# A change to a kernel

A Trainium2 kernel in Tile for eight cores. Each change is traced through the code before it is run; then its result is given, and at the end why.

## The inputs

From the reference program:

~~~python
kernel_name = 'mk_adj_resnorm_d2_adj_r2_9f2fad'
~~~

The reference program's inputs, by name, type and shape, before any split over the cores:

~~~text
x: bfloat16 [64, 128, 128]
adj: bfloat16 [64, 128, 128]
L0_gnn_W1: bfloat16 [128, 64]
L0_gnn_b1: bfloat16 [128]
L0_gnn_W2: bfloat16 [128, 128]
L0_gnn_b2: bfloat16 [128]
L0_gnn_Wa: bfloat16 [128, 128]
L0_gnn_Wd1: bfloat16 [128, 128]
L0_gnn_bd1: bfloat16 [128]
L0_gnn_Wd2: bfloat16 [128, 128]
L0_gnn_bd2: bfloat16 [128]
L1_gnn_weight: bfloat16 [128, 128]
L1_gnn_bias: bfloat16 [128]
~~~

## The kernel

This version passes the check below.

~~~python
import math
from contextlib import ExitStack
from concourse import mybir, bass
F32 = mybir.dt.float32
BF = mybir.dt.bfloat16
AF = mybir.ActivationFunctionType
OP = mybir.AluOpType
ET = mybir.EngineType
LN2 = math.log(2.0)
NB = 8
EPS = 1e-5
ORDER = [0, 1, 2, 3, 8, 4, 5, 6, 7]
POOL_S = {0, 1, 2, 3, 4, 5, 6}
ACT_EV = {1, 3, 5}
def input_shard_spec():
    ax = ("core_a", "core_b", "hbm")
    return {"x": (ax, None, None), "adj": (ax, None, None)}
def kernel(tc, ins, outs):
    nc = tc.nc
    out = outs[0]
    with ExitStack() as st:
        cst = st.enter_context(tc.sbuf_pool(name="cst", bufs=1))
        wk = st.enter_context(tc.sbuf_pool(name="wk", bufs=3))
        pbig = st.enter_context(tc.psum_pool(name="pbig", bufs=3))
        py = st.enter_context(tc.psum_pool(name="py", bufs=1))
        st.enter_context(tc.manual_schedule(engines={ET.PE, ET.Activation, ET.DVE, ET.Pool}))
        V, A, P, T = nc.vector, nc.scalar, nc.gpsimd, nc.tensor
        def big(dt=F32, n=1024):
            return pbig.tile([128, n], dt, name="big", tag="big")
        def bank(h, name, dt=F32):
            return py.tile([128, 512 if dt == F32 else 1024], dt, name=name, tag=f"y{h}")
        def con(shape, dt, name):
            return cst.tile(shape, dt, name=name)
        def vcopy(o, i):
            V.tensor_copy(out=o, in_=i)
        def acopy(o, i):
            A.activation(out=o, in_=i, func=AF.Copy)
        An = con([128, NB, 128], BF, "An")
        Xn = con([128, NB, 128], BF, "Xn")
        w1d = con([128, 128], BF, "w1d")
        w2n = con([128, 128], BF, "w2n")
        wan = con([128, 128], BF, "wan")
        wd1n = con([128, 128], BF, "wd1n")
        wd2n = con([128, 128], BF, "wd2n")
        WL = con([128, 128], BF, "WL")
        b1 = con([128, 1], BF, "b1")
        bd1 = con([128, 1], BF, "bd1")
        b2r = con([128, 128], BF, "b2r")
        bd2r = con([128, 128], BF, "bd2r")
        blr = con([128, 128], BF, "blr")
        S_, C_ = nc.sync.dma_start, nc.scalar.dma_start
        S_(out=An[:, 0:4, :], in_=ins["adj"][0:4].rearrange("b n m -> n b m"))
        C_(out=An[:, 4:8, :], in_=ins["adj"][4:8].rearrange("b n m -> n b m"))
        S_(out=w1d[:, 0:64], in_=ins["L0_gnn_W1"][:, :])
        C_(out=w2n[:], in_=ins["L0_gnn_W2"][:, :])
        S_(out=wan[:], in_=ins["L0_gnn_Wa"][:, :])
        C_(out=w1d[:, 64:128], in_=ins["L0_gnn_W1"][:, :])
        S_(out=Xn[:], in_=ins["x"][:, :, :].rearrange("b n m -> n b m"))
        C_(out=b2r[:], in_=ins["L0_gnn_b2"][:].partition_broadcast(128))
        S_(out=b1[:], in_=ins["L0_gnn_b1"][:].unsqueeze(1))
        S_(out=wd1n[:], in_=ins["L0_gnn_Wd1"][:, :])
        S_(out=wd2n[:], in_=ins["L0_gnn_Wd2"][:, :])
        S_(out=bd2r[:], in_=ins["L0_gnn_bd2"][:].partition_broadcast(128))
        S_(out=bd1[:], in_=ins["L0_gnn_bd1"][:].unsqueeze(1))
        S_(out=WL[:], in_=ins["L1_gnn_weight"][:, :])
        S_(out=blr[:], in_=ins["L1_gnn_bias"][:].partition_broadcast(128))
        A.preload_act_table(AF.Derivative_Erf)
        ones = con([128, 128], BF, "ones")
        P.memset(ones[:], 1.0)
        warm = bank(0, "warm")
        for _ in range(22):
            T.matmul(warm[:, 0:128], lhsT=ones[:], rhs=ones[:], start=True, stop=True)
        ident = con([128, 128], BF, "ident")
        P.affine_select(out=ident[:], in_=ones[:], compare_op=OP.is_equal, fill=0.0, base=0, pattern=[[-1, 128]], channel_multiplier=1)
        idd = con([128, 128, 2], BF, "idd")
        vcopy(idd[:], ident[:].unsqueeze(2).to_broadcast([128, 128, 2]))
        tri = con([128, 128], BF, "tri")
        P.affine_select(out=tri[:], in_=ones[:], compare_op=OP.is_gt, fill=0.0, base=0, pattern=[[1, 128]], channel_multiplier=-1)
        gi = con([128, 1], mybir.dt.int32, "gi")
        for h in range(2):
            P.iota(gi[64 * h:64 * h + 64, :], pattern=[[0, 1]], base=0, channel_multiplier=1)
        gb = con([128, 1], F32, "gb")
        V.tensor_scalar(out=gb[:], in0=gi[:], scalar1=-math.sqrt(0.5), scalar2=None, op0=OP.mult)
        gscale = math.sqrt(0.5) * 63.0 / 5.0
        iop = con([128, 2, 32], F32, "iop")
        P.memset(iop[:], -5.0)
        for h in range(2):
            P.iota(iop[:, h, 16 * h:16 * h + 16], pattern=[[1, 16]], base=1, channel_multiplier=0, allow_small_or_imprecise_dtypes=True)
        pid32 = con([128, 1], F32, "pid32")
        for h in range(4):
            P.iota(pid32[32 * h:32 * h + 32, :], pattern=[[0, 1]], base=0, channel_multiplier=1, allow_small_or_imprecise_dtypes=True)
        mhalf = con([128, NB], F32, "mhalf")
        P.memset(mhalf[:], -0.5)
        par = con([128, 2], F32, "par")
        V.tensor_scalar(out=par[:, 0:1], in0=pid32[:], scalar1=15.5, scalar2=None, op0=OP.is_lt)
        V.tensor_scalar(out=par[:, 1:2], in0=pid32[:], scalar1=15.5, scalar2=None, op0=OP.is_gt)
        NZ = con([128, NB, 128], BF, "NZ")
        AT2 = con([128, NB, 128, 2], BF, "AT2")
        A2d = con([128, NB, 128, 2], BF, "A2d")
        vals = con([128, NB + 1, 8], BF, "vals")
        vcmp = con([128, NB + 1, 8], BF, "vcmp")
        ov = con([128, NB], BF, "ov")
        k1 = con([128, NB], F32, "k1")
        Pm = con([128, NB, 32], BF, "Pm")
        WT = con([128, 5, 128], BF, "WT")
        W1T, W2T, WaT, Wd1T, Wd2T = (WT[:, k, :] for k in range(5))
        XT = con([128, NB, 128], BF, "XT")
        Wab = con([128, 128], BF, "Wab")
        b2c = con([128, 128], BF, "b2c")
        bd2c = con([128, 128], BF, "bd2c")
        rf = con([128, NB + 1, 128], BF, "rf")
        rb2 = con([128, NB, 128], BF, "rb2")
        G = {}
        def AT(b):
            return AT2[:, b, :, 0]
        def gauss_mm(grp):
            ep = big()
            for u, b in enumerate(grp):
                for q in range(4):
                    for hf in range(2):
                        lhs = vals[:, b, 4 * hf + q:4 * hf + q + 1].to_broadcast([128, 64])
                        T.matmul(ep[64 * hf:64 * hf + 64, 512 * u + 128 * q:512 * u + 128 * q + 128], lhsT=lhs, rhs=ident[:], start=True, stop=True)
            return ep
        def gauss_act(grp, ep):
            n = len(grp)
            g = con([128, 2, 512], BF, f"g{grp[0]}")
            A.activation(out=g[:, 0:n, :], in_=ep[:, 0:512 * n].rearrange("p (u n) -> p u n", u=n), func=AF.Derivative_Erf, bias=gb[:], scale=gscale)
            for u, b in enumerate(grp):
                G[b] = g[:, u, :]
        def gauss(grp):
            gauss_act(grp, gauss_mm(grp))
        def mkcmp(lo, hi):
            n = hi - lo
            eq = wk.tile([128, NB, 7], BF, name="eq")
            vcopy(vcmp[:, lo:hi, 0:1], vals[:, lo:hi, 0:1])
            V.tensor_tensor(out=eq[:, 0:n, :], in0=vals[:, lo:hi, 1:8], in1=vals[:, lo:hi, 0:7], op=OP.is_equal)
            V.scalar_tensor_tensor(out=vcmp[:, lo:hi, 1:8], in0=eq[:, 0:n, :], scalar=-1e30, in1=vals[:, lo:hi, 1:8], op0=OP.mult, op1=OP.add)
        Em, St, Ht, Mt = {}, {}, {}, {}
        def st_e(b):
            E = wk.tile([128, 4, 128, 2], BF, name="Em", bufs=5)
            src = AT2[:, b] if b < NB else Rc2[:]
            V.tensor_tensor(out=E[:], in0=src.unsqueeze(1).to_broadcast([128, 4, 128, 2]),
                            in1=vcmp[:, b, :].rearrange("p (a e) -> p a e", e=2).unsqueeze(2).to_broadcast([128, 4, 128, 2]), op=OP.is_equal)
            Em[b] = E
        def st_s(b):
            St[b] = []
            for e in range(1 if b < NB else 2):
                S = con([128, 4, 128, 2], BF, f"S{b}{e}")
                a2 = A2d[:, b] if b < NB else A2c[:, e]
                if b in POOL_S:
                    for sp in range(4):
                        P.tensor_tensor(out=S[:, sp], in0=Em[b][:, sp], in1=a2, op=OP.mult)
                else:
                    V.tensor_tensor(out=S[:], in0=Em[b][:], in1=a2.unsqueeze(1).to_broadcast([128, 4, 128, 2]), op=OP.mult)
                St[b].append(S)
        tvs = []
        for h in range(2):
            tp = big()
            for k in range(4):
                T.matmul(tp[:, 256 * k:256 * k + 256], lhsT=An[:, 4 * h + k, :], rhs=idd[:].rearrange("p a b -> p (a b)"), start=True, stop=True)
            tvs.append(tp[:].rearrange("p (b i e) -> p b i e", b=4, e=2))
        V.tensor_scalar(out=NZ[:], in0=An[:], scalar1=0.0, scalar2=None, op0=OP.not_equal)
        misc = bank(1, "misc")
        ct, cp, cp2, bp = misc[:, 0:128], misc[:, 128:256], misc[:, 256:384], misc[:, 384:512]
        for b in range(NB):
            T.matmul(ct[:, b:b + 1], lhsT=NZ[:, b, :], rhs=ones[:, 0:1], start=True, stop=True)
        wps = bank(0, "wps", BF)
        for k, src in enumerate((w1d, w2n, wan)):
            T.transpose(wps[:, 128 * k:128 * k + 128], src[:], ident[:])
        for k in range(4):
            V.max(out=vals[:, k, :], in_=tvs[0][:, k, :, 0])
        acopy(AT2[:, 0:4], tvs[0])
        e01 = gauss_mm([0, 1])
        V.tensor_scalar(out=ov[:], in0=ct[:, 0:NB], scalar1=8.5, scalar2=None, op0=OP.is_gt)
        T.matmul(ct[:, 8:16], lhsT=tri[:], rhs=ov[:], start=True, stop=True)
        for k in range(4):
            V.max(out=vals[:, 4 + k, :], in_=tvs[1][:, k, :, 0])
        acopy(AT2[:, 4:8], tvs[1])
        V.scalar_tensor_tensor(out=k1[:], in0=ct[:, 8:16], scalar=1.0, in1=ov[:], op0=OP.add, op1=OP.mult)
        gauss_act([0, 1], e01)
        gauss([2, 3])
        V.tensor_tensor(out=Pm[:].rearrange("p (a b) c -> p a b c", b=2), in0=iop[:].unsqueeze(1).to_broadcast([128, 4, 2, 32]),
                        in1=k1[:].rearrange("p (a b) -> p a b", b=2).unsqueeze(3).to_broadcast([128, 4, 2, 32]), op=OP.is_equal)
        for c in range(4):
            for e in range(2):
                T.matmul(cp[32 * c:32 * c + 32, :], lhsT=Pm[:, 2 * c + e, :], rhs=AT(2 * c + e), start=(e == 0), stop=(e == 1), skip_group_check=True)
        for b in range(NB):
            T.matmul(ct[:, 16 + b:17 + b], lhsT=AT(b), rhs=ones[:, 0:1], start=True, stop=True)
        mkcmp(0, NB)
        st_e(0)
        V.tensor_tensor(out=A2d[:, 0:2], in0=AT2[:, 0:2], in1=AT2[:, 0:2], op=OP.mult)
        st_s(0)
        vcopy(WT[:, 0:3, :], wps[:, 0:384].rearrange("p (b i) -> p b i", b=3))
        gauss([4, 5])
        xps = bank(0, "xps", BF)
        for b in range(NB):
            T.transpose(xps[:, 128 * b:128 * b + 128], Xn[:, b, :], ident[:])
        deg = con([128, NB], F32, "deg")
        nz = con([128, NB], F32, "nz")
        degs = con([128, NB], F32, "degs")
        dis = con([128, NB], F32, "dis")
        Ac = con([128, 128], BF, "Ac")
        v8 = con([128, 8], F32, "v8")
        Rc2 = con([128, 128, 2], BF, "Rc2")
        vcopy(Ac[:], cp)
        V.max(out=v8[:], in_=cp)
        V.tensor_scalar(out=deg[:], in0=ct[:, 16:16 + NB], scalar1=1.0, scalar2=None, op0=OP.add)
        acb = Ac[:].unsqueeze(2).to_broadcast([128, 128, 2])
        V.scalar_tensor_tensor(out=Rc2[:], in0=acb, scalar=v8[:, 7:8], in1=acb, op0=OP.is_lt, op1=OP.mult)
        V.tensor_scalar(out=nz[:], in0=deg[:], scalar1=0.0, scalar2=None, op0=OP.is_equal)
        V.max(out=vals[:, NB, :], in_=Rc2[:, :, 0])
        V.tensor_tensor(out=degs[:], in0=deg[:], in1=nz[:], op=OP.add)
        gauss([6, 7])
        st_e(1)
        mkcmp(NB, NB + 1)
        gauss([8])
        vcopy(XT[:], xps[:].rearrange("p (b i) -> p b i", b=NB))
        st_s(1)
        A.preload_act_table(AF.Softplus)
        b1f = con([128, 1], F32, "b1f")
        vcopy(b1f[:], b1[:])
        def st_h(b):
            g = G[b]
            hp = big()
            for hf in range(2):
                T.matmul(hp[:, 512 * hf:512 * hf + 512], lhsT=W1T[64 * hf:64 * hf + 64, :], rhs=g[64 * hf:64 * hf + 64, :], start=True, stop=True)
            h = wk.tile([128, 8, 128], BF, name="h")
            A.activation(out=h[:], in_=hp[:].rearrange("p (s n) -> p s n", s=8), func=AF.Softplus, bias=b1f[:], scale=math.sqrt(math.pi) / 2)
            Ht[b] = h
        rp = big()
        for b in range(NB):
            T.matmul(rp[:, 128 * b:128 * b + 128], lhsT=XT[:, b, :], rhs=WaT, start=True, stop=True)
        T.matmul(bp, lhsT=ones[:], rhs=W2T, start=True, stop=True)
        st_h(0)
        vcopy(rf[:, 0:NB, :], rp[:].rearrange("p (b i) -> p b i", b=NB))
        V.scalar_tensor_tensor(out=b2c[:], in0=bp, scalar=-LN2, in1=b2r[:], op0=OP.mult, op1=OP.add)
        V.tensor_tensor(out=A2d[:, 2:8], in0=AT2[:, 2:8], in1=AT2[:, 2:8], op=OP.mult)
        V.tensor_tensor(out=Wab[:], in0=WaT, in1=b2c[:], op=OP.mult)
        for c in range(4):
            for e in range(2):
                T.matmul(cp2[32 * c:32 * c + 32, :], lhsT=Pm[:, 2 * c + e, :], rhs=rf[:, 2 * c + e, :], start=(e == 0), stop=(e == 1), skip_group_check=True)
        st_e(2)
        st_s(2)
        rq = big()
        for b in range(NB):
            T.matmul(rq[:, 128 * b:128 * b + 128], lhsT=XT[:, b, :], rhs=Wab[:], start=True, stop=True)
        st_h(1)
        vcopy(rf[:, NB, :], cp2)
        vcopy(rb2[:], rq[:].rearrange("p (b i) -> p b i", b=NB))
        wq = bank(0, "wq", BF)
        for k, src in enumerate((wd1n, wd2n)):
            T.transpose(wq[:, 128 * k:128 * k + 128], src[:], ident[:])
        vcopy(WT[:, 3:5, :], wq[:, 0:256].rearrange("p (b i) -> p b i", b=2))
        bq = bank(1, "bq")
        T.matmul(bq[:, 0:128], lhsT=ones[:], rhs=Wd2T, start=True, stop=True)
        yT = []
        first = set()
        fen = con([1, 4], F32, "fen")
        A2c = con([128, 2, 128, 2], BF, "A2c")
        a2t = con([128, 128, 2], BF, "a2t")
        def ymm(b, lhsT, rhs):
            T.matmul(yT[b // 4][:, 128 * (b % 4):128 * (b % 4) + 128], lhsT=lhsT, rhs=rhs,
                     start=(b // 4) not in first, stop=True, skip_group_check=True)
            first.add(b // 4)
        def st_w(b):
            wp = big()
            for s in range(8):
                T.matmul(wp[:, 128 * s:128 * s + 128], lhsT=Ht[b][:, s, :], rhs=W2T, start=True, stop=True)
            m = wk.tile([128, 8, 128], BF, name="m")
            wv = wp[:].rearrange("p (s n) -> p s n", s=8)
            if b in ACT_EV:
                ws = wk.tile([128, 8, 128], BF, name="ws", bufs=2)
                acopy(ws[:], wv)
                wv = ws[:]
            V.tensor_tensor(out=m[:], in0=wv, in1=rf[:, b, :].unsqueeze(1).to_broadcast([128, 8, 128]), op=OP.mult)
            Mt[b] = m
        def st_y(b):
            m, Ss = Mt[b], St[b]
            if b < NB:
                ymm(b, rb2[:, b, :], A2d[:, b, :, 0])
                for s in range(8):
                    ymm(b, m[:, s, :], Ss[0][:, s // 2, :, s % 2])
            else:
                for c in (0, 2, 1, 3):
                    if c % 2:
                        vcopy(fen[:, c // 2:c // 2 + 1], yT[c // 2][0:1, 0:1])
                    sl = slice(32 * c, 32 * c + 32)
                    for e in range(2):
                        for s in range(8):
                            ymm(2 * c + e, m[sl, s, :], Ss[e][sl, s // 2, :, s % 2])
                for c in range(2):
                    vcopy(fen[:, 2 + c:3 + c], yT[c][0:1, 0:1])
        yS = con([128, NB, 128], BF, "yS")
        uS = con([128, NB, 128], BF, "uS")
        x1 = con([128, NB, 128], BF, "x1")
        ATn = con([128, NB, 128], BF, "ATn")
        Id = con([128, NB, 128], BF, "Id")
        tS = con([128, NB // 2, 2, 2, 64], BF, "tS")
        bd1f = con([128, 1], F32, "bd1f")
        def prep_d():
            P.tensor_tensor(out=dis[:], in0=degs[:], in1=mhalf[:], op=OP.pow)
            P.tensor_scalar(out=nz[:], in0=nz[:], scalar1=-1.0, scalar2=1.0, op0=OP.mult, op1=OP.add)
            P.tensor_tensor(out=dis[:], in0=dis[:], in1=nz[:], op=OP.mult)
        def prep_b(h):
            s4 = slice(4 * h, 4 * h + 4)
            ap_ = big()
            for k in range(4):
                o = ap_[:, 128 * k:128 * k + 128]
                T.matmul(o, lhsT=An[:, 4 * h + k, :], rhs=Id[:, 4 * h + k, :], start=(k == 0), stop=False, skip_group_check=True)
                T.matmul(o, lhsT=ident[:], rhs=Id[:, 4 * h + k, :], start=False, stop=True, skip_group_check=True)
            V.tensor_tensor(out=ATn[:, s4, :], in0=ap_[:, 0:512].rearrange("p (b i) -> p b i", b=4),
                            in1=dis[:, s4].unsqueeze(2).to_broadcast([128, 4, 128]), op=OP.mult)
        def ln_stats(src, n):
            st6 = wk.tile([128, 4, 6], F32, name="st6")
            mv = wk.tile([128, 4, 2], F32, name="mv")
            for k in range(n):
                V.bn_stats(out=st6[:, k, :], in_=src(k))
            for k in range(n):
                V.bn_aggr(out=mv[:, k, :], in_=st6[:, k, :])
            rs = wk.tile([128, 4], F32, name="rs")
            ve = wk.tile([128, 4], F32, name="ve")
            V.tensor_scalar(out=ve[:, 0:n], in0=mv[:, 0:n, 1], scalar1=EPS, scalar2=None, op0=OP.add)
            P.tensor_tensor(out=rs[:, 0:n], in0=ve[:, 0:n], in1=mhalf[:, 0:n], op=OP.pow)
            return mv, rs
        def ln_apply(src, dst, mv, rs, n, dve):
            if len(dve) < n:
                nm = wk.tile([128, 4], F32, name="nm")
                V.scalar_tensor_tensor(out=nm[:, 0:n], in0=mv[:, 0:n, 0], scalar=-1.0, in1=rs[:, 0:n], op0=OP.mult, op1=OP.mult)
            for k in range(n):
                if k in dve:
                    V.tensor_scalar(out=dst(k), in0=src(k), scalar1=mv[:, k, 0:1], scalar2=rs[:, k:k + 1], op0=OP.subtract, op1=OP.mult)
                else:
                    A.activation(out=dst(k), in_=src(k), func=AF.Identity, scale=rs[:, k:k + 1], bias=nm[:, k:k + 1])
        def node_group(lo, hi, mine, ps, dve1, dve2):
            n = hi - lo
            acopy(yS[:, lo:hi, :], yT[lo // 4][:, 128 * (lo % 4):128 * (lo % 4) + 128 * n].rearrange("p (b n) -> p b n", b=n))
            yield
            zp = ps()[:, 0:128 * n]
            T.matmul(zp, lhsT=Wd1T, rhs=yS[:, lo:hi, :], start=True, stop=True)
            A.activation(out=uS[:, lo:hi, :], in_=zp.rearrange("p (b n) -> p b n", b=n), func=AF.Softplus, bias=bd1f[:])
            yield
            wp = ps()[:, 0:128 * n]
            T.matmul(wp, lhsT=ident[:], rhs=Xn[:, lo:hi, :], start=True, stop=False, skip_group_check=True)
            T.matmul(wp, lhsT=ones[0:1, :], rhs=bd2c[0:1, :].unsqueeze(1).to_broadcast([1, n, 128]), start=False, stop=False, skip_group_check=True)
            for k in range(n):
                T.matmul(wp[:, 128 * k:128 * k + 128], lhsT=uS[:, lo + k, :], rhs=Wd2T, start=False, stop=True, skip_group_check=True)
            src = lambda k: wp[:, 128 * k:128 * k + 128]
            mv, rs = ln_stats(src, n)
            yield
            ln_apply(src, lambda k: x1[:, lo + k, :], mv, rs, n, dve1)
            yield
            tp = ps()[:, 0:128 * n]
            for k in range(n):
                T.matmul(tp[:, 128 * k:128 * k + 128], lhsT=x1[:, lo + k, :], rhs=ATn[:, lo + k, :], start=True, stop=True)
            for p in range(n // 2):
                acopy(tS[:, lo // 2 + p].rearrange("d k g i -> d g i k"), tp[:, 256 * p:256 * p + 256].rearrange("d (g i k) -> d g i k", g=2, k=2))
            yield
            op_ = ps()[:, 0:128 * n]
            opv = op_.rearrange("p (a k d) -> p a k d", k=2, d=128)
            T.matmul(op_, lhsT=ones[0:1, :], rhs=blr[0:1, :].unsqueeze(1).to_broadcast([1, n, 128]), start=True, stop=False, skip_group_check=True)
            x1v = x1[:, lo:hi, :].rearrange("p (a g) d -> p a g d", g=2)
            for k in range(2):
                for g in range(2):
                    T.matmul(opv[64 * g:64 * g + 64, :, k, :], lhsT=ident[:].rearrange("p (i k) -> p k i", k=2)[:, k, :], rhs=x1v[:, :, g, :],
                             start=False, stop=False, skip_group_check=True)
            for p in range(n // 2):
                for k in range(2):
                    T.matmul(opv[:, p, k, :], lhsT=tS[:, lo // 2 + p, k].rearrange("d g i -> d (g i)"), rhs=WL[:], start=False, stop=True, skip_group_check=True)
            src2 = lambda k: op_[:, 128 * k:128 * k + 128]
            mv, rs = ln_stats(src2, n)
            yield
            ln_apply(src2, lambda k: mine[:, k // 2, k % 2, :], mv, rs, n, dve2)
            yield
        groups = [(0, 4), (4, 6), (6, 8)]
        mines = [con([128, (hi - lo) // 2, 2, 128], BF, f"mine{lo}") for lo, hi in groups]
        evs = [con([128, 8, (hi - lo) // 2, 256], BF, f"every{lo}") for lo, hi in groups]
        orow = out[:, :, :].rearrange("(r a g) (i k) d -> a (g i) r (k d)", r=8, g=2, k=2)
        with tc.collective(replica_groups=[list(range(8))], shared_outs=[e[:] for e in evs], sems=3) as cc:
            def send(i):
                lo, hi = groups[i]
                inc = cc.remote_dma_broadcast_einops(evs[i][:].rearrange("p r a n -> p r (a n)"), mines[i][:].rearrange("p a k n -> p (a k n)"),
                                                     remote_sem=cc.sems[i], repeat="R p f -> S p R f")
                return inc
            def recv(i, inc):
                lo, hi = groups[i]
                cc.wait_inc(cc.sems[i], inc, acquire=[evs[i][:]])
                for a in range((hi - lo) // 2):
                    nc.sync.dma_start(out=orow[lo // 2 + a], in_=evs[i][:, :, a, :])
            V.tensor_tensor(out=a2t[:], in0=Rc2[:], in1=Rc2[:], op=OP.mult)
            st_e(3)
            st_s(3)
            V.scalar_tensor_tensor(out=bd2c[:], in0=bq[:, 0:128], scalar=-LN2, in1=bd2r[:], op0=OP.mult, op1=OP.add)
            for e in range(2):
                V.tensor_scalar(out=A2c[:, e], in0=a2t[:], scalar1=par[:, e:e + 1], scalar2=None, op0=OP.mult)
            vcopy(bd1f[:], bd1[:])
            yT.extend([bank(0, "yT0"), bank(1, "yT1")])
            gens = {}
            def step(g, k=1):
                for _ in range(k):
                    next(gens[g], None)
            prev = None
            for i, b in enumerate(ORDER):
                st_w(b)
                if prev is not None:
                    st_y(prev)
                if i + 2 < len(ORDER):
                    st_h(ORDER[i + 2])
                if i == 0:
                    st_e(8)
                    st_s(8)
                elif i == 1:
                    prep_d()
                    st_e(4)
                    st_s(4)
                    P.tensor_tensor(out=Id[:], in0=ident[:].unsqueeze(1).to_broadcast([128, NB, 128]),
                                    in1=dis[:].unsqueeze(2).to_broadcast([128, NB, 128]), op=OP.mult)
                elif i == 2:
                    st_e(5)
                    st_s(5)
                elif i == 3:
                    st_e(6)
                    st_s(6)
                elif i == 4:
                    st_e(7)
                    st_s(7)
                    prep_b(0)
                if prev == 8:
                    gens[0] = node_group(0, 4, mines[0], lambda: bank(0, "n0"), (), ())
                if 0 in gens:
                    step(0, 2)
                if i == 6:
                    prep_b(1)
                if prev == 5:
                    step(0, 9)
                    inc0 = send(0)
                    gens[1] = node_group(4, 6, mines[1], lambda: bank(0, "n1"), (1,), (1,))
                    step(1, 2)
                prev = b
            st_y(prev)
            step(1, 1)
            gens[2] = node_group(6, 8, mines[2], lambda: bank(1, "n2"), (1,), (1,))
            for _ in range(9):
                step(2)
                step(1)
            inc1 = send(1)
            inc2 = send(2)
            recv(0, inc0)
            recv(1, inc1)
            recv(2, inc2)
~~~

## The check

Each version is built for the chip and then run in the instruction-level simulator with its race detector on. The run must end, and the outputs must be finite and agree with the reference within bounds. A version can fail by a data race, a semaphore race, a deadlock, NaN or inf, wrong values, a read of memory that it has not written, or a refusal by the build. The simulator fills memory that was never written with NaN and refuses most reads of bytes that still belong to an earlier tile. Tile gives a tile its slot at its first write; tiles of one tag take their slots in the order in which the code first writes them, while other ready work may be reordered; a deadlock over slots is found when the kernel is built.

## Change 1, to the kernel above

~~~diff
--- before.py
+++ after.py
@@ -9,9 +9,9 @@
 LN2 = math.log(2.0)
 NB = 8
 EPS = 1e-5
-ORDER = [0, 1, 2, 3, 8, 4, 5, 6, 7]
-POOL_S = {0, 1, 2, 3, 4, 5, 6}
-ACT_EV = {1, 3, 5}
+ORDER = [0, 1, 8, 2, 3, 4, 5, 6, 7]
+POOL_S = {0, 1, 2, 3, 5, 6}
+ACT_EV = {1, 3, 5, 8, 7}
 def input_shard_spec():
     ax = ("core_a", "core_b", "hbm")
     return {"x": (ax, None, None), "adj": (ax, None, None)}
@@ -239,8 +239,6 @@
         for c in range(4):
             for e in range(2):
                 T.matmul(cp2[32 * c:32 * c + 32, :], lhsT=Pm[:, 2 * c + e, :], rhs=rf[:, 2 * c + e, :], start=(e == 0), stop=(e == 1), skip_group_check=True)
-        st_e(2)
-        st_s(2)
         rq = big()
         for b in range(NB):
             T.matmul(rq[:, 128 * b:128 * b + 128], lhsT=XT[:, b, :], rhs=Wab[:], start=True, stop=True)
@@ -386,64 +384,72 @@
                 cc.wait_inc(cc.sems[i], inc, acquire=[evs[i][:]])
                 for a in range((hi - lo) // 2):
                     nc.sync.dma_start(out=orow[lo // 2 + a], in_=evs[i][:, :, a, :])
-            V.tensor_tensor(out=a2t[:], in0=Rc2[:], in1=Rc2[:], op=OP.mult)
-            st_e(3)
-            st_s(3)
             V.scalar_tensor_tensor(out=bd2c[:], in0=bq[:, 0:128], scalar=-LN2, in1=bd2r[:], op0=OP.mult, op1=OP.add)
-            for e in range(2):
-                V.tensor_scalar(out=A2c[:, e], in0=a2t[:], scalar1=par[:, e:e + 1], scalar2=None, op0=OP.mult)
             vcopy(bd1f[:], bd1[:])
             yT.extend([bank(0, "yT0"), bank(1, "yT1")])
             gens = {}
-            def step(g, k=1):
-                for _ in range(k):
-                    next(gens[g], None)
+            NP = [lambda: bank(0, "n0"), lambda: big(), lambda: bank(1, "n2")]
+            def emit_es(i):
+                if i == 0:
+                    st_e(2)
+                    st_s(2)
+                    V.tensor_tensor(out=a2t[:], in0=Rc2[:], in1=Rc2[:], op=OP.mult)
+                    for e in range(2):
+                        V.tensor_scalar(out=A2c[:, e], in0=a2t[:], scalar1=par[:, e:e + 1], scalar2=None, op0=OP.mult)
+                    st_e(8)
+                    st_s(8)
+                elif i == 1:
+                    st_e(3)
+                    st_s(3)
+                    prep_d()
+                elif i == 2:
+                    st_e(4)
+                    st_s(4)
+                    P.tensor_tensor(out=Id[:], in0=ident[:].unsqueeze(1).to_broadcast([128, NB, 128]),
+                                    in1=dis[:].unsqueeze(2).to_broadcast([128, NB, 128]), op=OP.mult)
+                elif i == 3:
+                    st_e(5)
+                    st_s(5)
+                elif i == 4:
+                    st_e(6)
+                    st_s(6)
+                    prep_b(0)
+                elif i == 5:
+                    st_e(7)
+                    st_s(7)
+                elif i == 6:
+                    prep_b(1)
+            live = []
+            incs = {}
+            def slot():
+                for g in list(live):
+                    if next(gens[g], "end") == "end":
+                        incs[g] = send(g)
+                        live.remove(g)
+            def launch(g):
+                lo, hi = groups[g]
+                gens[g] = node_group(lo, hi, mines[g], NP[g], (1,), (1,))
+                live.append(g)
             prev = None
-            for i, b in enumerate(ORDER):
-                st_w(b)
+            for i in range(len(ORDER) + 1):
+                b = ORDER[i] if i < len(ORDER) else None
+                if b is not None:
+                    st_w(b)
+                slot()
                 if prev is not None:
                     st_y(prev)
                 if i + 2 < len(ORDER):
                     st_h(ORDER[i + 2])
-                if i == 0:
-                    st_e(8)
-                    st_s(8)
-                elif i == 1:
-                    prep_d()
-                    st_e(4)
-                    st_s(4)
-                    P.tensor_tensor(out=Id[:], in0=ident[:].unsqueeze(1).to_broadcast([128, NB, 128]),
-                                    in1=dis[:].unsqueeze(2).to_broadcast([128, NB, 128]), op=OP.mult)
-                elif i == 2:
-                    st_e(5)
-                    st_s(5)
-                elif i == 3:
-                    st_e(6)
-                    st_s(6)
-                elif i == 4:
-                    st_e(7)
-                    st_s(7)
-                    prep_b(0)
-                if prev == 8:
-                    gens[0] = node_group(0, 4, mines[0], lambda: bank(0, "n0"), (), ())
-                if 0 in gens:
-                    step(0, 2)
-                if i == 6:
-                    prep_b(1)
+                emit_es(i)
+                if prev == 3:
+                    launch(0)
                 if prev == 5:
-                    step(0, 9)
-                    inc0 = send(0)
-                    gens[1] = node_group(4, 6, mines[1], lambda: bank(0, "n1"), (1,), (1,))
-                    step(1, 2)
+                    launch(1)
+                if prev == 7:
+                    launch(2)
+                slot()
                 prev = b
-            st_y(prev)
-            step(1, 1)
-            gens[2] = node_group(6, 8, mines[2], lambda: bank(1, "n2"), (1,), (1,))
-            for _ in range(9):
-                step(2)
-                step(1)
-            inc1 = send(1)
-            inc2 = send(2)
-            recv(0, inc0)
-            recv(1, inc1)
-            recv(2, inc2)
+            while live:
+                slot()
+            for g in range(len(groups)):
+                recv(g, incs[g])
~~~

### Trace

1. The hunks in order.
 - Constants: `ORDER` becomes `[0, 1, 8, 2, 3, 4, 5, 6, 7]`; 4 leaves `POOL_S`; 8 and 7 join `ACT_EV` (tag `ws`).
 - Before `rq = big()`: `st_e(2)` and `st_s(2)` are removed (`Em`, `S20`).
 - Collective body: `a2t`, `A2c`, and E/S for 2 and 3 move into `emit_es`.
 - `step` gives way to `launch`/`slot`; the loop has ten trips.
 - Group 1 takes PSUM from `big()` (tag `big`) instead of `bank(0)`; group 0 gets `dve1 = dve2 = (1,)`.
 - `send(g)` fires when a generator ends; `recv` runs for 0, 1, 2 at the end.

2. Are E, S and h written before use under the new order? `st_h(0)` and `st_h(1)` stand before the loop. Trip 0 does `st_w(0)`, `st_h(8)`, then S2, `a2t`, `A2c`, S8. Trip 1: `st_w(1)`, `st_y(0)`, `st_h(2)`, S3, `prep_d`. Trip 2: `st_w(8)`, `st_y(1)`, `st_h(3)`, S4, `Id`. Trip 3: `st_w(2)`, `st_y(8)`, `st_h(4)`, S5. Trip 4: `st_w(3)`, `st_y(2)`, S6, `prep_b(0)`. S5, S6 and S7 come at trips 3, 4 and 5, and are read at trips 7, 8 and 9. `A2c` precedes `st_s(8)`, which precedes `st_y(8)`. `Rc2`, `par`, `vcmp[:, 8]`, `G[8]` and `rf[:, 8]` are all written before the loop. `A2d[:, 2:8]` also precedes it, so every producer comes first.

3. Does moving batch 8 before 2 and 3 upset accumulation? `start=(b // 4) not in first` makes `st_y(0)` the only start on yT0. The Trainium skill's PSUM page says a first matmul clears the bits of its whole bank, and later matmuls overwrite where the bit is clear. `st_y(8)`, c=1, is thus the first write to columns 256:512 of yT0 and overwrites; `st_y(2)` and `st_y(3)` then add. In yT1 the first write is c=2, batch 4, columns 0:128, with start; c=3 overwrites columns 256:512 and batches 4 to 7 add. The sums are complete whatever the order.

4. Could row tiles meet in one bank? c=0 and c=2 write yT0 and yT1. Before c=1, `vcopy(fen[:, c // 2:c // 2 + 1], yT[c // 2][0:1, 0:1])` reads yT0, so c=1 must wait for c=0 through that DVE read; c=3 does the same on yT1. The final two `fen` copies separate c=1 and c=3 from `st_y(2)` and later matmuls. `fen` reads column 0, written by batch 0 and batch 4 respectively. The new predecessor is `st_y(1)`, a 128-row matmul that uses every row group, so it is not a disjoint row tile running beside c=0. That hazard closes on the `fen` lines.

5. When does each group read yT? `prev == 3` holds at trip 5, after `st_y(3)`; yT0 then has 0, 1, 8, 2, 3. `prev == 5` holds at trip 7, after `st_y(5)`; columns 0:256 of yT1 are final, because batch 8 went in at trip 3. `prev == 7` holds at trip 9, where `b` is None and `st_y(7)` has run. The ten-trip range is what gets there: `range(len(ORDER) + 1)` ends at 9. `st_y(6)` writes yT1 after group 1's `acopy`; that is an ordinary tracked write after read.

6. Stages by hand; each generator has seven yields, so the eighth `next` returns "end".
 - Trip 5 end: g0 stage 1. Trip 6: stages 2 and 3. Trip 7: stage 4; then stage 5 with g1 stage 1. Trip 8: g0 6, g1 2; then g0 7, g1 3. Trip 9: g0 ends and `send(0)` runs, g1 4; then g1 5, g2 1.
 - Tail: (g1 6, g2 2), (7, 3), (`send(1)`, 4), 5, 6, 7, `send(2)`.
 `mines[g]` is complete at stage 7, before its send. `for g in list(live)` iterates a copy, so `live.remove(g)` skips nothing. `incs` has 0, 1 and 2 before the `recv` loop, and each group has its own `cc.sems[i]`, so no wait can be met by another group's increment in these lines.

7. Can the one-slot tags y0 and y1 lock? g0's first y0 tile after yT0 is written at stage 2, trip 6; the last yT0 read, the `acopy`, is stage 1 and earlier. g0's own four tiles follow one another, each read before the next is written. No other group uses y0 now. y1: g2's first tile is written in the tail, after its own stage 1 read yT1 and after g1's trip 7 read. `bq` is read by `bd2c` before yT1 is first written. Both tags close.

8. Can the three `big` slots lock, with engines held to code order? Tile writes in order: trip 4: wp3, hp5, prep; trip 5: wp4, hp6; trip 6: wp5, hp7, prep; trip 7: wp6; trip 8: wp7, then g1 zp, then g1 wp; trip 9: g1 tp; tail: g1 op_. Only g1's wp (stage 3 to stage 4) and op_ (stage 6 to 7) stay live across a `slot`. Between stages 3 and 4 stands trip 9's start, where `st_w` is skipped, so no `big` tile is written in between; stages 6 and 7 are adjacent likewise. zp, 256 columns, sits within one 512-column bank of the tile. No write waits on a later reader.

9. Do the wk tiles with three buffers hold? m: written at trip i, read at i+1, two live. h: two live after each `st_h`. `mv`/`rs`: g0 at trip 6, released at 7; g0 again at trip 8 mid, released at trip 8 end, where g1 writes its own; no more than two live. `nm` is written and read within one stage. `ws` with two buffers is read at once by the following multiply. Em with five is read by the next `st_s`. Every release precedes in code the write that needs it.

10. Are moved operands legal and ordered? S4 now runs on DVE from SBUF operands; S2 on Pool reads `Em` and `A2d`, both SBUF. For 8 and 7, `acopy` reads PSUM on ScalarE and DVE then takes `ws`; its only PSUM input disappears. `Id` at trip 2 follows `prep_d` at trip 1, and `prep_b(0)` at trip 4 feeds g0 stage 5 at trip 7; `prep_b(1)` at trip 6 precedes g1's and g2's stage 5. Group 0's split with `(1,)` has ScalarE and DVE reading the same bank; Tile serialises two engines on a tensor's bank, and `nm` is written because 1 < 4.

11. Is anything changed in value or space? `ws` adds one BF16 rounding for batches 7 and 8, as batches 1, 3 and 5 already have. No new named tile appears, so SBUF does not grow, and PSUM stays at three two-bank tiles plus two banks.

12. Weighing: nothing found fails. The riskiest new access is batch 8's row-tiled accumulation now sitting mid-stream in yT0, closed by the `fen` copies and the single start per bank; next is group 1 in `big`, closed by the count in step 8. How the collective issues its sends is not shown, but each send follows its producers. The forecast is a pass.

Verdict before the run: it passes the check (chance of passing: 87 in 100).

### Result

The version passed the check.

## Why change 1 passed

A near version deadlocked:

~~~text
concourse.bass_interp.DeadlockException: Deadlock detected!
Tile n1_864 (needed by I-865, InstMatmult from kernel.py::337) is waiting for a slot of tag 'y0' of pool 'py' (bufs=1); all of that tag's slots are held by n0_840.
If the tiles on a line above must be live at the same time, raise bufs= for their tag or give some of them another tag.
Core 0, ins I-866, InstActivation from kernel.py::338 deadlocked waiting for instruction I-865, InstMatmult from kernel.py::337 to complete in instruction I-866
Core 0, ins I-867, InstMatmult from kernel.py::260 deadlocked waiting for instruction I-865, InstMatmult from kernel.py::337 to start in instruction I-867
[cut]
~~~

From that version to this one:

~~~diff
--- before.py
+++ after.py
@@ -389,5 +389,5 @@
             yT.extend([bank(0, "yT0"), bank(1, "yT1")])
             gens = {}
-            NP = [lambda: bank(0, "n0"), lambda: bank(0, "n1"), lambda: bank(1, "n2")]
+            NP = [lambda: bank(0, "n0"), lambda: big(), lambda: bank(1, "n2")]
             def emit_es(i):
                 if i == 0:
~~~

The place that could most easily have broken is the overlap of group 0 and group 1, which the earlier kernel did not have: it ran `step(0, 9)` to finish group 0 before group 1 took `bank(0, "n1")`. Here `slot()` advances both.

At trip 8's first `slot()`, group 0 runs stage 6, writing `op_` in tag y0. Group 1 then runs stage 2, writing `zp`. Group 0's `op_` is read again only in stage 7, by `ln_apply(src2, ...)`.

`NP = [lambda: bank(0, "n0"), lambda: big(), lambda: bank(1, "n2")]` puts `zp` in another tag. The near version differs only in `lambda: bank(0, "n1")`. Its message says `n1_864` waits for a slot of `y0` (bufs=1) "held by n0_840". Counted on from the hunk that starts at line 239, line 337 is the `zp` matmul, 338 its Softplus and 260 the matmul in `ymm`, so I-865 and I-866 are group 1's stage 2. The 23 numbers between 840 and 864 match the nineteen instructions and four `wk` tiles of group 0's stage 6 after its `ps()`, so `n0_840` is that `op_`.

With `manual_schedule` covering PE and Activation, group 0's later ScalarE `ln_apply` stands behind I-866, which needs I-865, which needs that slot: a cycle. The rule comes from the message and the code: a one-slot tag cannot take a new tile while a reader of the old one is queued behind the new tile's user.

On a chip. No chip run of this version is shown, and a pass in the simulator leaves that open.

The trace in hindsight. Steps 6, 7 and 8 decided it. Step 6 puts group 0's stage 6 and group 1's stage 2 in the same `slot()`. Step 7 records "No other group uses y0 now", the fact that separates this version from the near one, and step 8 counts group 1's tiles through `big`. Recounted, seven yields, the launches at trips 5, 7 and 9, and the `big` order from trip 4 all hold. Step 12 ranks batch 8's accumulation ahead of this overlap; the near run shows a deadlock only at the overlap. The result settles the slot doubt at the build, and the `first` and `fen` doubts for the simulator only. The sends' internals are, as step 12 says, not shown.

To carry over. When a change interleaves generators that used to run one after another, list for each yield which PSUM tile is still to be read, and check that no other generator first writes the same one-slot tag before that read in an engine's code order.
